# A change to a kernel

A Trainium2 kernel in raw Bass. Each change is traced through the code before it is run; then its result is given, and at the end why.

## The inputs

The reference program's inputs, by name, type and shape:

~~~text
x: float32 [3327, 512]
adj: int32 [3327, 3327]
L0_gnn_w_self: float32 [512, 512]
L0_gnn_w_neigh: float32 [512, 512]
L1_gnn_W: float32 [512, 512]
L1_gnn_a: float32 [256, 1]
L2_gnn_W_lin: float32 [512, 512]
L2_gnn_attn_w: float32 [128]
L3_gnn_W_self: float32 [512, 512]
L3_gnn_b_self: float32 [512]
L3_gnn_W_nb: float32 [512, 512]
L3_gnn_b_nb: float32 [512]
L3_gnn_W_comb: float32 [1024, 512]
L3_gnn_b_comb: float32 [512]
~~~

## The kernel

This version passes the check below. Parts that the changes do not touch are left out, as marked.

~~~python
import concourse.bass as bass
from concourse import mybir
from contextlib import ExitStack
P = 128
N, D = 3327, 512
T = (N + P - 1) // P
NP = T * P
TAIL = N - (T - 1) * P
SPLIT = 120
K = D // P
HALF = NP // 2
CT = 4
CW = CT * P
NCH = (T + CT - 1) // CT
CH = [(0, 7), (7, 6), (13, 7), (20, 6)]
# ... lines 16 to 24 left out
class Chain:
    def __init__(self, eng, sem, per_step=0, step=0):
        self.eng, self.sem, self.at, self.per, self.n = eng, sem, step * per_step, per_step, 0
    def __call__(self, ins):
        self.n += 1
        ins.then_inc(self.sem, 1)
        self.eng.wait_ge(self.sem, self.at + self.n)
    def done(self):
        assert self.n == self.per, (self.n, self.per)
def warm(t):
    return not isinstance(t, int) or t >= 2
def in_pairs(eng, n, body):
    body(0, 0)
    body(1, 1)
    last = n - 2 + n % 2 if n % 2 == 0 else n - 1
    with eng.Fori(2, last - 1, 2) as t:
        body(t, 0)
# ... lines 42 to 47 stand in the diff
            return ctx.enter_context(nc.sbuf_tensor("w_" + name, shape, dt))
        def sem(name):
            return ctx.enter_context(nc.semaphore("w_" + name))
        names = ["L0_gnn_w_self", "L2_gnn_W_lin", "L3_gnn_W_self", "L3_gnn_W_nb"]
        src = {n: sb(n, [P, K, D]) for n in names}
        trans = {n: sb(n + "_t", [P, K, D]) for n in names}
        wneigh = sb("wneigh", [P, K, D])
        comb = sb("comb", [P, 2 * K, D])
# ... lines 56 to 64 left out
        loaded, consts, matrix_done, bank_read, chain = (
            sem("loaded"), sem("consts"), sem("matrix_done"), sem("bank_read"), sem("chain"))
# ... lines 67 to 72 left out
        def _(sp):
            def rows(ap):
                return ap.rearrange("(k p) c -> p k c", p=P)
            for i, n in enumerate(names):
                sp.dma_start(src[n][:], rows(w[n])).then_inc(mat_in[i], 16)
                if i == 0:
                    sp.dma_start(wneigh[:], rows(w["L0_gnn_w_neigh"])).then_inc(loaded, 16)
            sp.dma_start(comb[:], rows(w["L3_gnn_W_comb"])).then_inc(loaded, 16)
# ... lines 81 to 97 left out
        def _(pool):
            pc = Chain(pool, pool_chain)
# ... lines 100 to 104 left out
        def _(pe):
            pe.wait_ge(consts, 1)
            m = 0
            for i, n in enumerate(names):
# ... lines 109 to 119 left out
            for i, n in enumerate(names[2:]):
# ... lines 121 to 138 left out
        def _(dve):
            link = Chain(dve, chain)
# ... lines 141 to 151 left out
            link(nc.vector.reduce_sum(nsum[:], wneigh[:], AX.X))
            for k in range(K):
                last = nc.vector.tensor_scalar(ndiag[:, k, :], ident[:], nsum[:, k:k + 1], None, ALU.mult)
# ... lines 155 to 165 left out
def layer0_block(nc, x, adj, w, scr, ident, adjT, h, scores, degree, hmean, ones):
    H, d = 4, 128
    with ExitStack() as ctx:
# ... lines 169 to 172 left out
        def sem(name):
            return ctx.enter_context(nc.semaphore("l0_" + name))
        rows = [sb(f"rows{i}", [P, HALF], I32) for i in range(2)]
        rows_bf = [sb(f"rows_bf{i}", [P, HALF], BF16) for i in range(2)]
        x0row = sb("x0row", [P, NP])
# ... lines 178 to 183 left out
        xT = sb("xT", [P, K, P])
        x1 = [sb(f"x1{i}", [P, D]) for i in range(2)]
        x1T = sb("x1T", [P, K, P])
        hsum = hmean
        s4 = sb("s4", [P, 4])
        deg2 = [sb(f"deg2_{i}", [P, 2]) for i in range(2)]
# ... lines 190 to 194 left out
        ve = sb("ve", [P, 1])
        sd = sb("sd", [P, 1])
        rstd = sb("rstd", [P, 1])
        tp = [pb(f"tp{i}", [P, 1024], BF16) for i in range(2)]
        p_x, p_y, p_x1, p_h = pb("px", [P, D]), pb("py", [P, D]), pb("px1", [P, D]), pb("ph", [P, D])
        prod = pb("prod", [P, 2 * D])
        consts_in, x0_in, sum_done, prod_ready, score_done = (
            sem("consts_in"), sem("x0_in"), sem("sum_done"), sem("prod_ready"), sem("score_done"))
        pads_zero, last_pad = sem("pads_zero"), sem("last_pad")
        rows_in = [sem(f"rows_in{i}") for i in range(2)]
        x_in = [sem(f"x_in{i}") for i in range(2)]
        ident_ready, chain = sem("ident_ready"), sem("chain")
        conv_done, tp_done, cols_ready = sem("conv_done"), sem("tp_done"), sem("cols_ready")
        px_done, xT_ready, y_done = sem("px_done"), sem("xT_ready"), sem("y_done")
        s_ready, y_read, res_done, var_ready, std_ready, x1_ready = (
            sem("s_ready"), sem("y_read"), sem("res_done"), sem("var_ready"), sem("std_ready"), sem("x1_ready"))
# ... lines 211 to 217 stand in the diff
        tail = (T - 1) * P
        block = ctx.enter_context(nc.Block())
        @block.sync
        def _(sp):
            for dst, src in ((w0, scr["w0t"]), (w1, w["L1_gnn_W"].rearrange("(k p) c -> p k c", p=P)),
                             (avec, w["L1_gnn_a"].rearrange("a b -> (a b)").partition_broadcast(P)),
                             (nrow, scr["nrow"])):
                sp.dma_start(dst[:], src).then_inc(consts_in, 16)
            sp.dma_start(x0row[:, 0:N], scr["x0"][0:N].partition_broadcast(P)).then_inc(x0_in, 16)
            def body(t, b):
                edge = isinstance(t, int) and t == T - 1
                for hf in range(2):
                    width = HALF if hf == 0 else N - HALF
                    at = slice(hf * HALF, hf * HALF + width)
                    if not (isinstance(t, int) and t == 0):
                        sp.wait_ge(rows_free[hf], 2 * t)
                    if edge:
                        sp.wait_ge(last_pad, hf + 1)
                        for lo, hi in ((0, SPLIT), (SPLIT, TAIL)):
                            sp.dma_start(rows[hf][lo:hi, 0:width],
                                         adj[tail + lo:tail + hi, at]).then_inc(rows_in[hf], 16)
                    else:
                        sp.dma_start(rows[hf][:, 0:width], adj_t[t, :, at]).then_inc(rows_in[hf], 16)
                if warm(t):
                    sp.wait_ge(res_done, t - 1)
                if edge:
                    sp.wait_ge(last_pad, 3)
                    for lo, hi in ((0, SPLIT), (SPLIT, TAIL)):
                        sp.dma_start(xin[b][lo:hi, :], x[tail + lo:tail + hi, :]).then_inc(x_in[b], 16)
                else:
                    sp.dma_start(xin[b][:], x_t[t]).then_inc(x_in[b], 16)
            in_pairs(sp, T, body)
        @block.gpsimd
        def _(pool):
            nc.gpsimd.memset(x0row[:, N:NP], 0.0)
            nc.gpsimd.memset(rows[1][:, HALF - 1:HALF], 0).then_inc(pads_zero, 1)
            nc.gpsimd.memset(h[:, :, :, d:d + 1], 1.0)
            nc.gpsimd.memset(hsum[:], 0.0).then_inc(hsum_done, 1)
            def late(t, b):
                pool.wait_ge(x1_ready, t + 1)
                pool.dma_start(x1_t[t], x1[b][:]).then_inc(x1_stored[b], 16)
                pool.wait_ge(h_ready, t + 1)
                pool.wait_ge(hsum_done, t + 1)
                nc.gpsimd.tensor_tensor(hsum[:].rearrange("p (h d) -> p h d", d=d), h[:, t, :, 0:d],
                                        hsum[:].rearrange("p (h d) -> p h d", d=d), ALU.add).then_inc(hsum_done, 1)
            def body(t, b):
                if not (isinstance(t, int) and t == 0):
                    late(t - 1, 1 - b)
            in_pairs(pool, T, body)
            late(T - 1, 1)
            for b in range(2):
                pool.wait_ge(x1_stored[b], 16 * (T // 2))
        @block.tensor
# ... lines 271 to 288 stand in the diff
                for k in range(K):
                    last = nc.tensor.transpose(p_x[:, k * P:(k + 1) * P], xin[b][:, k * P:(k + 1) * P], ident[:])
                last.then_inc(px_done, 1)
            def project0(t):
                pe.wait_ge(xT_ready, t + 1)
                if not (isinstance(t, int) and t == 0):
                    pe.wait_ge(y_read, t)
                for k in range(K):
                    last = nc.tensor.matmul(p_y[:], xT[:, k, :], w0[:, k, :], start=(k == 0), stop=(k == K - 1))
                last.then_inc(y_done, 1)
            def transpose1(t, b):
                pe.wait_ge(x1_ready, t + 1)
                if not (isinstance(t, int) and t == 0):
                    pe.wait_ge(x1T_ready, t)
                for k in range(K):
                    last = nc.tensor.transpose(p_x1[:, k * P:(k + 1) * P], x1[b][:, k * P:(k + 1) * P], ident[:])
                last.then_inc(px1_done, 1)
            def project1(t):
                pe.wait_ge(x1T_ready, t + 1)
                if not (isinstance(t, int) and t == 0):
                    pe.wait_ge(h_ready, t)
# ... lines 310 to 390 stand in the diff
                nc.vector.tensor_tensor(degree[:, bass.ds(t, 1)], deg2[b][:, 0:1], deg2[b][:, 1:2],
                                        ALU.add).then_inc(s_ready, 1)
                dve.wait_ge(s_ready, 2 * t + 1)
                nc.vector.scalar_tensor_tensor(out=s[b][:], in0=degree[:, bass.ds(t, 1)], scalar=1.0, in1=s1[:],
                                               op0=ALU.min, op1=ALU.mult).then_inc(s_ready, 1)
                dve.wait_ge(s_ready, 2 * t + 2)
            def head_scores(t):
                dve.wait_ge(h_ready, t + 1)
                for k in range(2):
                    nc.vector.tensor_tensor(prod[:, k * D:(k + 1) * D].rearrange("p (h d) -> p h d", d=d),
                                            h[:, t, :, 0:d],
                                            avec[:, k * d:(k + 1) * d].unsqueeze(1).to_broadcast([P, H, d]),
                                            ALU.mult).then_inc(prod_ready, 1)
                dve.wait_ge(prod_ready, 2 * t + 2)
                nc.vector.reduce_sum(scores[:, t, 0:2 * H], prod[:].rearrange("p (h d) -> p h d", d=d),
                                     AX.X).then_inc(score_done, 1)
# ... lines 407 to 413 stand in the diff
                    dve.wait_ge(px1_done, t - 1)
                dve.wait_ge(y_done, t + 1)
                if first:
                    dve.wait_ge(consts_in, 64)
                nc.vector.scalar_tensor_tensor(out=res[:], in0=nrow[:], scalar=s[b][:], in1=p_y[:],
                                               op0=ALU.mult, op1=ALU.add).then_inc(y_read, 1)
                dve.wait_ge(y_read, t + 1)
                nc.vector.scalar_tensor_tensor(out=res[:], in0=res[:], scalar=0.0, in1=xin[b][:],
                                               op0=ALU.max, op1=ALU.add).then_inc(res_done, 1)
                dve.wait_ge(res_done, t + 1)
                link(nc.vector.bn_stats(st[:], res[:]))
# ... lines 425 to 448 stand in the diff
        self.ident, self.h, self.scores, self.extra, self.mean = ident, h, scores, extra, mean
        self.rho_rows = rho_rows
        self.x_in_t = x_old.rearrange("(t p) c -> t p c", p=P)
        self.x_out_t = x_new.rearrange("(t p) c -> t p c", p=P)
        self.parts = [(i, min(P, H * T - i)) for i in range(0, H * T, P)]
        sb, sem = self.sb, self.sem
        self.Bj, self.qj, self.rho = sb("Bj", [P, T, H]), sb("qj", [P, T, H]), sb("rho", [P, H, T])
# ... lines 456 to 461 left out
        self.sm, self.nm, self.ss, self.var, self.rstd, self.shift = (
            sb(n, [P, 1]) for n in ("sm", "nm", "ss", "var", "rstd", "shift"))
        (self.smax_ready, self.smax_all_ready, self.args_ready, self.exps_ready, self.rhoT_done,
         self.rhoT_out, self.rho_stored, self.hB_ready, self.chain, self.const_ready) = (
            sem(n) for n in ("smax_ready", "smax_all_ready", "args_ready", "exps_ready", "rhoT_done",
                             "rhoT_out", "rho_stored", "hB_ready", "chain", "const_ready"))
        self.x_in = [sem(f"x_in{i}") for i in range(2)]
        self.x_out = [sem(f"x_out{i}") for i in range(2)]
        (self.den_ready, self.rden_ready, self.z_ready, self.elu_ready, self.sum_ready, self.r_ready,
         self.var_ready, self.rstd_ready, self.tile_done, self.act_chain) = (
            sem(n) for n in ("den_ready", "rden_ready", "z_ready", "elu_ready", "sum_ready", "r_ready",
                             "var_ready", "rstd_ready", "tile_done", "act_chain"))
    def sb(self, name, shape, dt=F32):
        return self.ctx.enter_context(self.nc.sbuf_tensor(self.tag + name, shape, dt))
    def sem(self, name):
        return self.ctx.enter_context(self.nc.semaphore(self.tag + name))
    def vector_factors(self, dve):
        nc, H, scores = self.nc, self.H, self.scores
        link = Chain(dve, self.chain)
# ... lines 481 to 488 left out
        link(nc.vector.tensor_tensor(sj, sj, top, ALU.subtract))
        nc.vector.tensor_scalar(si, si, 1.0 - SLOPE, 60.0, ALU.mult, ALU.min)
        nc.vector.tensor_scalar(sj, sj, -75.0, None, ALU.max).then_inc(self.args_ready, 1)
    def vector_rho(self, dve, bank):
        for i, (r0, n) in enumerate(self.parts):
# ... lines 494 to 497 left out
    def tensor_rho(self, pe, bank):
        pe.wait_ge(self.exps_ready, 3)
        flat = self.rho[:].rearrange("p h t -> p (h t)")
        for i, (r0, n) in enumerate(self.parts):
# ... lines 502 to 504 left out
    def sync_rho(self, sp):
        sp.wait_ge(self.rhoT_out, len(self.parts))
        for i, (r0, n) in enumerate(self.parts):
            sp.dma_start(self.rho_rows[r0:r0 + n, :], self.rl[0:n, i * P:(i + 1) * P]).then_inc(self.rho_stored, 16)
        sp.wait_ge(self.rho_stored, 16 * len(self.parts))
    def scalar_exps(self, act):
        nc, H, scores = self.nc, self.H, self.scores
        act.wait_ge(self.args_ready, 1)
        nc.scalar.activation(self.qj[:], scores[:, :, H:2 * H], ACT.Exp, scale=SLOPE - 1.0).then_inc(self.exps_ready, 1)
# ... lines 514 to 516 left out
    def pool_scale(self, pool):
        nc, H, d, h = self.nc, self.H, self.d, self.h
        pool.wait_ge(self.smax_ready, 1)
        nc.gpsimd.partition_all_reduce(self.smax_all[:], self.smax[:], P,
                                       bass.bass_isa.ReduceOp.max).then_inc(self.smax_all_ready, 1)
        pool.wait_ge(self.exps_ready, 3)
        def scale(t, b):
            nc.gpsimd.tensor_tensor(h[:, t, :, :], h[:, t, :, :],
                                    self.Bj[:, t, :].unsqueeze(2).to_broadcast([P, H, d + 1]),
                                    ALU.mult).then_inc(self.hB_ready, 1)
        in_pairs(pool, T, scale)
        pool.wait_ge(self.const_ready, 1)
    def pool_denominators(self, pool, att, c):
# ... lines 530 to 532 left out
        nc.gpsimd.tensor_tensor(den, den, self.extra[:, bass.ds(CT * c, width)].unsqueeze(2).to_broadcast([P, width, H]),
# ... lines 534 to 539 left out
    def pool_tile(self, pool, att, c, i):
# ... lines 541 to 545 left out
        ins = nc.gpsimd.tensor_tensor(z[:].rearrange("p (h d) -> p h d", d=d), att[:, i, :, 0:d],
                                      self.rden[:, i, :].unsqueeze(2).to_broadcast([P, H, d]), ALU.mult)
        if self.mean is not None:
            nc.gpsimd.tensor_tensor(e[:], self.mean[:], self.extra[:, bass.ds(n, 1)].to_broadcast([P, D]),
                                    ALU.mult).then_inc(self.z_ready, 1)
# ... lines 551 to 562 left out
        pool.wait_ge(self.var_ready, n + 1)
        nc.gpsimd.tensor_tensor(self.rstd[:], self.var[:], self.mhalf[:], ALU.pow).then_inc(self.rstd_ready, 1)
    def scalar_tile(self, act, c, i):
# ... lines 566 to 568 left out
        link = Chain(act, self.act_chain, 4, n)
# ... lines 570 to 572 left out
        if self.mean is not None:
# ... lines 574 to 577 left out
            nc.scalar.activation(e[:], e[:], ACT.Relu, scale=-1.0, bias=1.0).then_inc(self.elu_ready, 1)
        act.wait_ge(self.r_ready, n + 1)
        link(nc.scalar.activation(z[:], x[:], ACT.Copy, accum_out=self.sm[:]))
        link(nc.scalar.mul(self.nm[:], self.sm[:], -1.0 / D))
        link(nc.scalar.activation(z[:], x[:], ACT.Square, bias=self.nm[:], accum_out=self.ss[:]))
        nc.scalar.activation(self.var[:], self.ss[:], ACT.Identity, bias=self.epsc[:],
                             scale=1.0 / D).then_inc(self.var_ready, 1)
        act.wait_ge(self.rstd_ready, n + 1)
        link(nc.scalar.activation(self.shift[:], self.nm[:], ACT.Identity, scale=self.rstd[:]))
        nc.scalar.activation(x[:], x[:], ACT.Identity, bias=self.shift[:], scale=self.rstd[:]).then_inc(self.tile_done, 1)
        act.wait_ge(self.tile_done, n + 1)
        act.dma_start(self.x_out_t[n], x[:]).then_inc(self.x_out[b], 16)
        link.done()
# ... lines 591 to 595 left out
def attention1_block(nc, scr, ident, adjT, h, scores, empty, hmean):
    H, d = 4, 128
    SUB = 2
    S = T // SUB
    banks = [(0, 3), (3, 1)]
    with ExitStack() as ctx:
        A = Attention(nc, ctx, "a1_", H, scr["x1"], scr["x2"], scr["rho"], ident, h, scores, empty, hmean)
# ... lines 603 to 612 left out
        def _(sp):
            A.sync_rho(sp)
            def chunk(c, cb):
                w = chunk_tiles(c)
                for head in range(H):
                    if not (isinstance(c, int) and c == 0 and head < 2):
                        sp.wait_ge(w_ready, S * (H * c + head - 1))
                    sp.dma_start(rho_b[head % 2][:, 0:w * P],
                                 scr["rho"][bass.ds(head * T + CT * c, w), :].rearrange("a b -> (a b)")
# ... lines 622 to 625 left out
        def _(dve):
            A.vector_factors(dve)
            A.vector_rho(dve, p_rho)
            def chunk(c, cb):
                w = chunk_tiles(c) * P
                for head in range(H):
                    dve.wait_ge(rho_in[head % 2], 32 * c + 16 * (head // 2) + 16)
                    def step(s, b):
# ... lines 634 to 637 left out
                        for k in range(SUB):
                            last = nc.vector.scalar_tensor_tensor(
                                out=wgt[b][:, k, 0:w], in0=rho_b[head % 2][:, 0:w],
                                scalar=A.qj[:, bass.ds(SUB * s + k, 1), head],
                                in1=adjT[:, bass.ds(SUB * s + k, 1), bass.ds(CW * c, w)].rearrange("p a c -> p (a c)"),
                                op0=ALU.max, op1=ALU.mult)
                        last.then_inc(w_ready, 1)
                    in_pairs(dve, S, step)
            in_pairs(dve, NCH, chunk)
        @block.tensor
        def _(pe):
            A.tensor_rho(pe, p_rho)
            def chunk(c, cb):
                w = chunk_tiles(c)
                for head in range(H):
                    bank = acc[head % 2]
                    def step(s, b):
# ... lines 655 to 657 left out
                        first, end = isinstance(s, int) and s == 0, isinstance(s, int) and s == S - 1
                        if isinstance(c, int) and c == 0 and head == 0:
                            pe.wait_ge(A.hB_ready, SUB * (s + 1))
                        if first and not (isinstance(c, int) and c == 0 and head < 2):
                            pe.wait_ge(att_ready, H * c + head - 1)
                        for k in range(SUB):
                            for m, (i0, cnt) in enumerate(banks):
                                for i in range(i0, min(i0 + cnt, w)):
                                    last = nc.tensor.matmul(
                                        bank[m][:, (i - i0) * (d + 1):(i - i0 + 1) * (d + 1)],
                                        wgt[b][:, k, i * P:(i + 1) * P],
                                        h[:, bass.ds(SUB * s + k, 1), head, :].rearrange("p a c -> p (a c)"),
                                        start=first and k == 0 and i == i0, stop=end and k == SUB - 1,
                                        skip_group_check=True)
                        last.then_inc(w_used, 1)
                    in_pairs(pe, S, step)
            in_pairs(pe, NCH, chunk)
        @block.gpsimd
        def _(pool):
# ... lines 677 to 682 left out
            in_pairs(pool, NCH, chunk)
        @block.scalar
        def _(act):
            A.scalar_exps(act)
            def chunk(c, cb):
                w = chunk_tiles(c)
                for head in range(H):
                    act.wait_ge(w_used, S * (H * c + head + 1))
                    for m, (i0, cnt) in enumerate(banks):
                        cnt = min(i0 + cnt, w) - i0
                        if cnt > 0:
                            last = nc.scalar.copy(att[cb][:, i0:i0 + cnt, head, :],
# ... lines 695 to 698 left out
            in_pairs(act, NCH, chunk)
# ... lines 700 to 702 left out
def attention2_block(nc, scr, ident, adjT, h, scores, padrow):
    H, d = 8, 64
    Q = 4
    with ExitStack() as ctx:
        A = Attention(nc, ctx, "a2_", H, scr["x2"], scr["x3"], scr["rho"], ident, h, scores, padrow, None)
# ... lines 708 to 710 left out
        sums = A.sb("sums", [P, 3, CW])
# ... lines 712 to 719 left out
        def _(sp):
            A.sync_rho(sp)
            by_head = scr["rho"].rearrange("(h t) p -> h (t p)", h=H)
            def chunk(c, cb):
                w = chunk_tiles(c) * P
                for q in range(2):
                    if not (isinstance(c, int) and c == 0):
                        sp.wait_ge(w_ready, T * (2 * c + q - 1))
                    sp.dma_start(rho_b[q][:, :, 0:w],
                                 by_head[q * Q:(q + 1) * Q, bass.ds(CW * c, w)].partition_broadcast(P)
# ... lines 730 to 733 left out
        def _(dve):
            A.vector_factors(dve)
            A.vector_rho(dve, back[0])
            def chunk(c, cb):
                w = chunk_tiles(c) * P
                for q in range(2):
                    dve.wait_ge(rho_in[q], 16 * c + 16)
                    def step(j, b):
# ... lines 742 to 744 left out
                        for k in range(Q):
                            last = nc.vector.scalar_tensor_tensor(
                                out=wgt[b][:, k, 0:w], in0=rho_b[q][:, k, 0:w],
                                scalar=A.qj[:, bass.ds(j, 1), q * Q + k],
# ... lines 749 to 841 left out
def project2_block(nc, scr, attn_w, ident, h, scores):
    H, d = 8, 64
    with ExitStack() as ctx:
# ... lines 845 to 848 left out
        def sem(name):
            return ctx.enter_context(nc.semaphore("p2_" + name))
        w2 = sb("w2", [P, K, D])
        avec = sb("avec", [P, 2 * d])
        prod = sb("prod", [P, 2 * D])
        xin = [sb(f"xin{i}", [P, D]) for i in range(2)]
        xT = [sb(f"xT{i}", [P, K, P]) for i in range(2)]
        p_x, p_h = ([pb(f"{n}{i}") for i in range(2)] for n in ("px", "ph"))
        consts_in, px_done, xT_ready, h_done, h_ready, prod_ready, score_done = (
            sem("consts_in"), sem("px_done"), sem("xT_ready"), sem("h_done"), sem("h_ready"),
# ... lines 859 to 863 left out
        def _(sp):
            sp.dma_start(w2[:], scr["w2t"]).then_inc(consts_in, 16)
            sp.dma_start(avec[:], attn_w.partition_broadcast(P)).then_inc(consts_in, 16)
            def body(t, b):
                if warm(t):
                    sp.wait_ge(px_done, t - 1)
                sp.dma_start(xin[b][:], x_t[t]).then_inc(x_in[b], 16)
# ... lines 871 to 875 left out
        def _(pe):
            pe.wait_ge(consts_in, 32)
            def transposes(t, b):
                pe.wait_ge(x_in[b], 8 * (t - b) + 16)
                if warm(t):
                    pe.wait_ge(xT_ready, t - 1)
                for k in range(K):
                    last = nc.tensor.transpose(p_x[b][:, k * P:(k + 1) * P], xin[b][:, k * P:(k + 1) * P], ident[:])
                last.then_inc(px_done, 1)
            def project(t, b):
                pe.wait_ge(xT_ready, t + 1)
# ... lines 887 to 891 left out
            def body(t, b):
                transposes(t, b)
                if not (isinstance(t, int) and t == 0):
                    project(t - 1, 1 - b)
# ... lines 896 to 898 left out
        def _(dve):
            def body(t, b):
                dve.wait_ge(px_done, t + 1)
                if warm(t):
                    dve.wait_ge(h_done, t - 1)
                nc.vector.tensor_copy(xT[b][:].rearrange("p k c -> p (k c)"), p_x[b][:]).then_inc(xT_ready, 1)
                if warm(t):
                    head_scores(t - 2)
            def head_scores(t):
                dve.wait_ge(h_ready, t + 1)
                for k in range(2):
                    nc.vector.tensor_tensor(prod[:, k * D:(k + 1) * D].rearrange("p (h d) -> p h d", d=d),
                                            h[:, t, :, 0:d],
                                            avec[:, k * d:(k + 1) * d].unsqueeze(1).to_broadcast([P, H, d]),
                                            ALU.mult).then_inc(prod_ready, 1)
                dve.wait_ge(prod_ready, 2 * t + 2)
                nc.vector.reduce_sum(scores[:, t, 0:2 * H], prod[:].rearrange("p (h d) -> p h d", d=d),
                                     AX.X).then_inc(score_done, 1)
                dve.wait_ge(score_done, t + 1)
# ... lines 918 to 922 left out
        def _(act):
            def body(t, b):
                act.wait_ge(h_done, t + 1)
                nc.scalar.copy(h[:, t, :, 0:d], p_h[b][:].rearrange("p (h d) -> p h d", d=d)).then_inc(h_ready, 1)
            in_pairs(act, T, body)
def layer3_block(nc, out, scr, ident, adjT, degree):
    with ExitStack() as ctx:
# ... lines 930 to 933 left out
        def sem(name):
            return ctx.enter_context(nc.semaphore("l3_" + name))
# ... lines 936 to 938 left out
        with ExitStack() as c2:
            def sb2(name, shape, dt=F32):
                return c2.enter_context(nc.sbuf_tensor("l3_" + name, shape, dt))
# ... lines 942 to 944 left out
            xT = [sb2(f"xT{i}", [P, K, P]) for i in range(2)]
            zt = [sb2(f"zt{i}", [P, D]) for i in range(2)]
            r1, r2 = sb2("r1", [P, D]), sb2("r2", [P, D])
            p_x, p_z, p_y = ([pb(f"{n}{i}", c2) for i in range(2)] for n in ("px", "pz", "py"))
            consts_in, px_done, xT_ready, zy_done, z_ready, y_ready, r1_ready, mid_ready, r2_ready = (
                sem("consts_in"), sem("px_done"), sem("xT_ready"), sem("zy_done"), sem("z_ready"),
# ... lines 951 to 956 left out
            def _(sp):
# ... lines 958 to 960 left out
                def body(t, b):
                    if warm(t):
                        sp.wait_ge(px_done, t - 1)
                    sp.dma_start(xin[b][:], x_t[t]).then_inc(x_in[b], 16)
# ... lines 965 to 967 left out
                def body(t, b):
                    pool.wait_ge(z_ready, t + 1)
                    pool.dma_start(z_t[t], zt[b][:]).then_inc(z_out[b], 16)
# ... lines 971 to 974 left out
            def _(pe):
                pe.wait_ge(consts_in, 48)
                def transposes(t, b):
                    pe.wait_ge(x_in[b], 8 * (t - b) + 16)
                    if warm(t):
                        pe.wait_ge(xT_ready, t - 1)
                    for k in range(K):
                        last = nc.tensor.transpose(p_x[b][:, k * P:(k + 1) * P], xin[b][:, k * P:(k + 1) * P], ident[:])
                    last.then_inc(px_done, 1)
                def project(t, b):
                    pe.wait_ge(xT_ready, t + 1)
# ... lines 986 to 992 left out
                def body(t, b):
                    transposes(t, b)
                    if not (isinstance(t, int) and t == 0):
                        project(t - 1, 1 - b)
# ... lines 997 to 999 left out
            def _(act):
                def body(t, b):
                    act.wait_ge(px_done, t + 1)
                    if warm(t):
                        act.wait_ge(zy_done, t - 1)
                    nc.scalar.copy(xT[b][:].rearrange("p k c -> p (k c)"), p_x[b][:]).then_inc(xT_ready, 1)
                    if not (isinstance(t, int) and t == 0):
                        high(t - 1, 1 - b)
                def high(t, b):
                    act.wait_ge(zy_done, t + 1)
                    nc.scalar.copy(parts[:, t, 0, :], p_y[b][:]).then_inc(hi_ready, 1)
# ... lines 1011 to 1015 left out
                def body(t, b):
                    dve.wait_ge(hi_ready, t + 1)
                    if warm(t):
                        dve.wait_ge(z_out[b], 8 * (t - b))
                    nc.vector.tensor_tensor(zt[b][:], p_z[b][:], bias[:], ALU.add).then_inc(z_ready, 1)
                    nc.vector.tensor_tensor(r1[:], p_y[b][:], parts[:, t, 0, :], ALU.subtract).then_inc(r1_ready, 1)
                    dve.wait_ge(r1_ready, t + 1)
                    nc.vector.tensor_copy(parts[:, t, 1, :], r1[:]).then_inc(mid_ready, 1)
                    dve.wait_ge(mid_ready, t + 1)
                    nc.vector.tensor_tensor(r2[:], r1[:], parts[:, t, 1, :], ALU.subtract).then_inc(r2_ready, 1)
                    dve.wait_ge(r2_ready, t + 1)
                    nc.vector.tensor_copy(parts[:, t, 2, :], r2[:])
# ... lines 1028 to 1031 left out
        res = sb("res", [P, D])
        o = [sb(f"o{i}", [P, D]) for i in range(2)]
        rdeg = sb("rdeg", [P, T])
        st, mv, ve, sd, rstd = sb("st", [P, 6]), sb("mv", [P, 2]), sb("ve", [P, 1]), sb("sd", [P, 1]), sb("rstd", [P, 1])
        spacer = sb("spacer", [P, 1])
        acc = [pb(f"acc{i}") for i in range(2)]
        cols_ready, sum_done, chain, acc_read, var_ready, std_ready, o_ready, xz_used, chain0, res_ready = (
            sem("cols_ready"), sem("sum_done"), sem("chain"), sem("acc_read"), sem("var_ready"),
            sem("std_ready"), sem("o_ready"), sem("xz_used"), sem("chain0"), sem("res_ready"))
# ... lines 1041 to 1054 left out
            def body(t, b):
                if warm(t):
                    sp.wait_ge(res_ready, t - 1)
                sp.dma_start(xin[b][:], x_t[t]).then_inc(in_[b], 16)
                sp.dma_start(zin[b][:], z_t[t]).then_inc(in_[b], 16)
                if warm(t):
                    store(t - 2, b)
# ... lines 1062 to 1067 left out
        def _(act):
            def convert(t, b):
                if warm(t):
                    act.wait_ge(sum_done, t - 1)
                nc.scalar.copy(cols[b][:], adjT[:, :, bass.ds(t * P, P)]).then_inc(cols_ready, 1)
            def root(t):
                act.wait_ge(var_ready, t + 1)
                nc.scalar.activation(sd[:], ve[:], ACT.Sqrt).then_inc(std_ready, 1)
            def body(t, b):
                convert(t, b)
                if warm(t):
                    root(t - 2)
# ... lines 1080 to 1083 left out
        def _(pe):
            def body(t, b):
                pe.wait_ge(cols_ready, t + 1)
                if warm(t):
                    pe.wait_ge(acc_read, t - 1)
                for j in range(T):
                    for p in range(3):
                        last = nc.tensor.matmul(acc[b][:], cols[b][:, j, :], parts[:, j, p, :],
                                                start=(j == 0 and p == 0), stop=(j == T - 1 and p == 2))
                last.then_inc(sum_done, 1)
            in_pairs(pe, T, body)
        @block.vector
        def _(dve):
# ... lines 1097 to 1099 left out
            def body(t, b):
                link = Chain(dve, chain, 3, t)
                dve.wait_ge(sum_done, t + 1)
                dve.wait_ge(in_[b], 16 * (t - b) + 32)
                if not (isinstance(t, int) and t == 0):
                    dve.wait_ge(o_ready, t)
                nc.vector.scalar_tensor_tensor(out=res[:], in0=acc[b][:], scalar=rdeg[:, bass.ds(t, 1)], in1=zin[b][:],
                                               op0=ALU.mult, op1=ALU.add).then_inc(acc_read, 1)
                dve.wait_ge(acc_read, t + 1)
                nc.vector.scalar_tensor_tensor(out=res[:], in0=res[:], scalar=0.0, in1=xin[b][:],
                                               op0=ALU.max, op1=ALU.add).then_inc(res_ready, 1)
                dve.wait_ge(res_ready, t + 1)
                link(nc.vector.bn_stats(st[:], res[:]))
                nc.vector.memset(spacer[:], 0.0)
                link(nc.vector.bn_aggr(mv[:], st[:]))
                nc.vector.tensor_scalar(ve[:], mv[:, 1:2], EPS, None, ALU.add).then_inc(var_ready, 1)
                dve.wait_ge(std_ready, t + 1)
                link(nc.vector.reciprocal(rstd[:], sd[:]))
                if warm(t):
                    dve.wait_ge(o_out[b], 8 * (t - b))
                nc.vector.tensor_scalar(o[b][:], res[:], mv[:, 0:1], rstd[:], ALU.subtract,
                                        ALU.mult).then_inc(o_ready, 1)
                link.done()
            in_pairs(dve, T, body)
def build(nc, w, out):
# ... lines 1125 to 1131 left out
    with ExitStack() as ctx:
# ... lines 1133 to 1140 left out
        adjT = sb("adjT", [P, T, NP], U8)
        with ExitStack() as c2:
            hbuf = c2.enter_context(nc.sbuf_tensor("hbuf", [P, T * (D + 8)], F32))
            scores = c2.enter_context(nc.sbuf_tensor("scores", [P, T, 16], F32))
# ... lines 1145 to 1180 left out
~~~

## The check

Each version is built for the chip and then run in the instruction-level simulator with its race detector on. The run must end, and the outputs must be finite and agree with the reference within bounds. A version can fail by a data race, a semaphore race, a deadlock, NaN or inf, wrong values, a read of memory that it has not written, or a refusal by the build. The simulator fills memory that was never written with NaN and refuses most reads of bytes that still belong to an earlier tile. The race detector takes semaphore waits and drains, with what follows from them, as order. Queue order serves between TensorE's matmuls and transposes, except in the row-tile case below; on another engine it does not order a compute instruction's write after an earlier compute instruction's read, whatever the distance. It also counts as data races, when nothing orders them, two engines on one PSUM bank and 32-partition quadrant, reads included; two matmuls from different row tiles of one tiling mode into one bank and quadrant; and two Pool instructions in which different Q7 cores both read or both write the same 16 partitions, the cores being counted from each operand's start partition. A wait on an engine's compute instruction covers its earlier compute instructions. Most reads of SBUF or PSUM bytes last written under another tensor's name are refused, padding included.

## Change 1, to the kernel above

~~~diff
--- before.py
+++ after.py
@@ -42,6 +42,16 @@
         body(t + 1, 1)
     for t in range(last, n):
         body(t, t % 2)
+def skewed(eng, body):
+    for j in range(-2, 2):
+        body(j, j % 2)
+    with eng.Fori(2, T - 5, 2) as j:
+        body(j, 0)
+        body(j + 1, 1)
+    for j in range(T - 4, T + 1):
+        body(j, j % 2)
+def exists(t):
+    return not isinstance(t, int) or 0 <= t < T
 def weights_block(nc, w, scr, ident, ones):
     with ExitStack() as ctx:
         def sb(name, shape, dt=F32):
@@ -211,7 +221,7 @@
         px1_done, x1T_ready, h_done, h_ready = sem("px1_done"), sem("x1T_ready"), sem("h_done"), sem("h_ready")
         rows_free = [sem(f"rows_free{i}") for i in range(2)]
         x1_stored = [sem(f"x1_stored{i}") for i in range(2)]
-        hsum_done, hmean_done = sem("hsum_done"), sem("hmean_done")
+        hsum_done, hmean_done, rstd_ready = sem("hsum_done"), sem("hmean_done"), sem("rstd_ready")
         adj_t = adj[0:(T - 1) * P, :].rearrange("(t p) c -> t p c", p=P)
         x_t = x[0:(T - 1) * P, :].rearrange("(t p) c -> t p c", p=P)
         x1_t = scr["x1"].rearrange("(t p) c -> t p c", p=P)
@@ -271,18 +281,17 @@
         def _(pe):
             pe.wait_ge(consts_in, 64)
             pe.wait_ge(ident_ready, 1)
-            def early(t, b):
-                for c, (j0, n) in enumerate(CH):
-                    hf = c // 2
-                    if c % 2 == 0:
-                        pe.wait_ge(conv_done, 2 * t + hf + 1)
+            def columns(t, hf):
+                pe.wait_ge(conv_done, 2 * t + hf + 1)
+                for c in (2 * hf, 2 * hf + 1):
                     if c >= 2 or not (isinstance(t, int) and t == 0):
                         pe.wait_ge(cols_ready, 4 * t + c - 1)
-                    for i in range(n):
-                        o = (j0 + i) * P - hf * HALF
+                    for i in range(CH[c][1]):
+                        o = (CH[c][0] + i) * P - hf * HALF
                         last = nc.tensor.transpose(tp[c % 2][:, i * P:(i + 1) * P],
                                                    rows_bf[hf][:, o:o + P], identb[:])
                     last.then_inc(tp_done, 1)
+            def transpose0(t, b):
                 pe.wait_ge(x_in[b], 8 * (t - b) + 16 + (16 if isinstance(t, int) and t == T - 1 else 0))
                 if not (isinstance(t, int) and t == 0):
                     pe.wait_ge(xT_ready, t)
@@ -310,81 +319,102 @@
                 for k in range(K):
                     last = nc.tensor.matmul(p_h[:], x1T[:, k, :], w1[:, k, :], start=(k == 0), stop=(k == K - 1))
                 last.then_inc(h_done, 1)
-            def body(t, b):
-                early(t, b)
-                first = isinstance(t, int) and t == 0
-                if not first:
-                    transpose1(t - 1, 1 - b)
-                project0(t)
-                if not first:
-                    project1(t - 1)
-            in_pairs(pe, T, body)
-            transpose1(T - 1, 1)
-            project1(T - 1)
+            def body(j, b):
+                if exists(j + 1):
+                    columns(j + 1, 0)
+                if exists(j - 1):
+                    transpose1(j - 1, 1 - b)
+                if exists(j):
+                    project0(j)
+                if exists(j + 1):
+                    columns(j + 1, 1)
+                    transpose0(j + 1, 1 - b)
+                if exists(j - 1):
+                    project1(j - 1)
+            skewed(pe, body)
             pe.wait_ge(hsum_done, T + 1)
             nc.tensor.matmul(p_y[:], ones[:], hsum[:], start=True, stop=True).then_inc(hmean_done, 1)
         @block.scalar
         def _(act):
-            def late(t):
-                act.wait_ge(var_ready, t + 1)
-                nc.scalar.activation(sd[:], ve[:], ACT.Sqrt).then_inc(std_ready, 1)
+            def convert(t, b, hf):
+                edge = 16 if isinstance(t, int) and t == T - 1 else 0
+                act.wait_ge(rows_in[hf], 16 * t + 16 + edge)
+                if not (isinstance(t, int) and t == 0):
+                    act.wait_ge(tp_done, 4 * (t - 1) + 2 * (hf + 1))
+                elif hf == 0:
+                    act.wait_ge(pads_zero, 1)
+                if hf == 0 and warm(t):
+                    act.wait_ge(s_ready, 2 * (t - 1))
+                nc.scalar.activation(rows_bf[hf][:], rows[hf][:], ACT.Copy,
+                                     accum_out=deg2[b][:, hf:hf + 1]).then_inc(conv_done, 1)
+            def release(t, hf):
+                act.wait_ge(conv_done, 2 * t + hf + 1)
+                act.sem_inc(rows_free[hf], 1)
+            def columns(t, hf):
+                for c in (2 * hf, 2 * hf + 1):
+                    act.wait_ge(tp_done, 4 * t + c + 1)
+                    j0, n = CH[c]
+                    nc.scalar.copy(adjT[:, j0:j0 + n, bass.ds(t * P, P)],
+                                   tp[c % 2][:, 0:n * P].rearrange("p (n c) -> p n c", c=P)).then_inc(cols_ready, 1)
+            def turned0(t):
+                act.wait_ge(px_done, t + 1)
+                if not (isinstance(t, int) and t == 0):
+                    act.wait_ge(y_done, t)
+                nc.scalar.copy(xT[:].rearrange("p k c -> p (k c)"), p_x[:]).then_inc(xT_ready, 1)
+            def turned1(t):
                 act.wait_ge(px1_done, t + 1)
                 if not (isinstance(t, int) and t == 0):
                     act.wait_ge(h_done, t)
                 nc.scalar.copy(x1T[:].rearrange("p k c -> p (k c)"), p_x1[:]).then_inc(x1T_ready, 1)
+            def root(t):
+                act.wait_ge(var_ready, t + 1)
+                nc.scalar.activation(sd[:], ve[:], ACT.Sqrt).then_inc(std_ready, 1)
+            def projected(t):
                 act.wait_ge(h_done, t + 1)
                 nc.scalar.copy(h[:, t, :, 0:d], p_h[:].rearrange("p (h d) -> p h d", d=d)).then_inc(h_ready, 1)
-            def body(t, b):
-                first = isinstance(t, int) and t == 0
-                for hf in range(2):
-                    edge = 16 if isinstance(t, int) and t == T - 1 else 0
-                    act.wait_ge(rows_in[hf], 16 * t + 16 + edge)
-                    if not first:
-                        act.wait_ge(tp_done, 4 * (t - 1) + 2 * (hf + 1))
-                    elif hf == 0:
-                        act.wait_ge(pads_zero, 1)
-                    if hf == 0 and warm(t):
-                        act.wait_ge(s_ready, 2 * (t - 1))
-                    nc.scalar.activation(rows_bf[hf][:], rows[hf][:], ACT.Copy,
-                                         accum_out=deg2[b][:, hf:hf + 1]).then_inc(conv_done, 1)
-                    act.wait_ge(conv_done, 2 * t + hf + 1)
-                    act.sem_inc(rows_free[hf], 1)
-                for c, (j0, n) in enumerate(CH):
-                    act.wait_ge(tp_done, 4 * t + c + 1)
-                    nc.scalar.copy(adjT[:, j0:j0 + n, bass.ds(t * P, P)],
-                                   tp[c % 2][:, 0:n * P].rearrange("p (n c) -> p n c", c=P)).then_inc(cols_ready, 1)
-                act.wait_ge(px_done, t + 1)
-                if not first:
-                    act.wait_ge(y_done, t)
-                nc.scalar.copy(xT[:].rearrange("p k c -> p (k c)"), p_x[:]).then_inc(xT_ready, 1)
-                if not first:
-                    late(t - 1)
-            in_pairs(act, T, body)
-            late(T - 1)
+            def body(j, b):
+                if exists(j + 2):
+                    convert(j + 2, b, 0)
+                    release(j + 2, 0)
+                if exists(j + 1):
+                    columns(j + 1, 0)
+                if exists(j - 1):
+                    turned1(j - 1)
+                if exists(j + 2):
+                    convert(j + 2, b, 1)
+                    release(j + 2, 1)
+                if exists(j + 1):
+                    columns(j + 1, 1)
+                if exists(j):
+                    root(j)
+                if exists(j + 1):
+                    turned0(j + 1)
+                if exists(j - 1):
+                    projected(j - 1)
+            skewed(act, body)
             act.wait_ge(hmean_done, 1)
             nc.scalar.mul(hmean[:], p_y[:], 1.0 / N)
         @block.vector
         def _(dve):
             nc.vector.tensor_copy(identb[:], ident[:]).then_inc(ident_ready, 1)
-            def sums(t):
-                for hf in range(2):
-                    edge = 16 if isinstance(t, int) and t == T - 1 else 0
-                    dve.wait_ge(rows_in[hf], 16 * t + 16 + edge)
-                    if isinstance(t, int) and t == 0:
-                        dve.wait_ge(pads_zero, 1)
-                        dve.wait_ge(x0_in, 16)
-                    for k in range(2):
-                        if k == 1:
-                            dve.wait_ge(sum_done, 4 * t + 2 * hf + 1)
-                        nc.vector.scalar_tensor_tensor(
-                            out=prod[:, 0:HALF // 2], in0=rows[hf][:, k * HALF // 2:(k + 1) * HALF // 2], scalar=1.0,
-                            in1=x0row[:, (2 * hf + k) * HALF // 2:(2 * hf + k + 1) * HALF // 2],
-                            op0=ALU.mult, op1=ALU.mult, accum_out=s4[:, 2 * hf + k:2 * hf + k + 1]).then_inc(sum_done, 1)
-                    dve.wait_ge(sum_done, 4 * t + 2 * hf + 2)
-                    dve.sem_inc(rows_free[hf], 1)
-                    if isinstance(t, int) and t == T - 2:
-                        dve.wait_ge(conv_done, 2 * t + hf + 1)
-                        nc.vector.memset(rows[hf][96:P, :], 0).then_inc(last_pad, 1)
+            def sums(t, hf):
+                edge = 16 if isinstance(t, int) and t == T - 1 else 0
+                dve.wait_ge(rows_in[hf], 16 * t + 16 + edge)
+                if isinstance(t, int) and t == 0:
+                    dve.wait_ge(pads_zero, 1)
+                    dve.wait_ge(x0_in, 16)
+                for k in range(2):
+                    if k == 1:
+                        dve.wait_ge(sum_done, 4 * t + 2 * hf + 1)
+                    nc.vector.scalar_tensor_tensor(
+                        out=prod[:, 0:HALF // 2], in0=rows[hf][:, k * HALF // 2:(k + 1) * HALF // 2], scalar=1.0,
+                        in1=x0row[:, (2 * hf + k) * HALF // 2:(2 * hf + k + 1) * HALF // 2],
+                        op0=ALU.mult, op1=ALU.mult, accum_out=s4[:, 2 * hf + k:2 * hf + k + 1]).then_inc(sum_done, 1)
+                dve.wait_ge(sum_done, 4 * t + 2 * hf + 2)
+                dve.sem_inc(rows_free[hf], 1)
+                if isinstance(t, int) and t == T - 2:
+                    dve.wait_ge(conv_done, 2 * t + hf + 1)
+                    nc.vector.memset(rows[hf][96:P, :], 0).then_inc(last_pad, 1)
             def degrees(t, b):
                 dve.wait_ge(conv_done, 2 * t + 2)
                 nc.vector.reduce_sum(s1[:], s4[:], AX.X)
@@ -407,7 +437,7 @@
                 dve.wait_ge(score_done, t + 1)
             def norm(t, b):
                 first = isinstance(t, int) and t == 0
-                link = Chain(dve, chain, 3, t)
+                link = Chain(dve, chain, 2, t)
                 res = x1[b]
                 if warm(t):
                     dve.wait_ge(x1_stored[b], 8 * (t - b))
@@ -425,24 +455,30 @@
                 nc.vector.memset(spacer[:], 0.0)
                 link(nc.vector.bn_aggr(mv[:], st[:]))
                 nc.vector.tensor_scalar(ve[:], mv[:, 1:2], EPS, None, ALU.add).then_inc(var_ready, 1)
+                link.done()
+            def scale(t, b):
+                res = x1[b]
                 dve.wait_ge(std_ready, t + 1)
-                link(nc.vector.reciprocal(rstd[:], sd[:]))
+                nc.vector.reciprocal(rstd[:], sd[:]).then_inc(rstd_ready, 1)
+                dve.wait_ge(rstd_ready, t + 1)
                 nc.vector.tensor_scalar(x1[b][:], res[:], mv[:, 0:1], rstd[:], ALU.subtract,
                                         ALU.mult).then_inc(x1_ready, 1)
-                link.done()
-            def body(t, b):
-                sums(t)
-                degrees(t, b)
-                if warm(t):
-                    head_scores(t - 2)
-                if not (isinstance(t, int) and t == 0):
-                    norm(t - 1, 1 - b)
-                if isinstance(t, int) and t == T - 2:
+            def body(j, b):
+                if exists(j + 2):
+                    sums(j + 2, 0)
+                if exists(j - 2):
+                    head_scores(j - 2)
+                if exists(j + 2):
+                    sums(j + 2, 1)
+                if exists(j):
+                    norm(j, b)
+                if exists(j + 2):
+                    degrees(j + 2, b)
+                if exists(j):
+                    scale(j, b)
+                if isinstance(j, int) and j == T - 3:
                     nc.vector.memset(xin[1][96:P, :], 0.0).then_inc(last_pad, 1)
-            in_pairs(dve, T, body)
-            head_scores(T - 2)
-            norm(T - 1, 1)
-            head_scores(T - 1)
+            skewed(dve, body)
 class Attention:
     def __init__(self, nc, ctx, tag, H, x_old, x_new, rho_rows, ident, h, scores, extra, mean):
         self.nc, self.ctx, self.tag, self.H, self.d = nc, ctx, tag, H, D // H
~~~

### Trace

1. Diff in order.
   - `skewed` and `exists` are new helpers.
   - Semaphore `rstd_ready` is added in layer 0.
   - PE `early` splits into `columns(t, hf)` (banks `tp`, `rows_bf`, `conv_done`, `cols_ready`, `tp_done`) and `transpose0` (`p_x`, `xin`), driven by a new `body(j, b)`.
   - ACT splits into `convert`, `release`, `columns`, `turned0`, `turned1`, `root`, `projected`.
   - DVE `sums` takes `hf`; `Chain` goes from 3 to 2 per step; `norm` loses its end to `scale`.
   - The DVE body is skewed, and the three tail calls after `in_pairs` are removed.

2. Range of `skewed`. N = 3327 gives T = 26. The prologue runs j = -2, -1, 0, 1. `Fori(2, T - 5, 2)` is 2, 4, ..., 20, which with `j + 1` covers 2..21. The epilogue `range(T - 4, T + 1)` is 22..26. So j covers -2..26 once each, and Python's `j % 2` gives 0, 1 for -2, -1. Inside the loop j+2 is at most 23 and j-2 at least 0, so `exists` returning True there is sound. The int tests for t == 0 fall on j = -2 (j+2), -1 (j+1), 0 (j) and 1 (j-1), all ints. T-2 = 24 falls on j = 22, and T-1 = 25 on j = 23 or later, also ints.

3. Does PE `columns` agree with ACT? At j = 10, PE `columns(11, 0)` waits `conv_done` 23, given by `convert(11, 0)` at j = 9. It waits `cols_ready` 43 and 44, given by ACT `columns(10, 1)` at j = 9. ACT `convert(12, 0)` waits `tp_done` 46, which is exactly PE `columns(11, 0)`. ACT `convert(12, 1)` waits `tp_done` 48, which is PE `columns(11, 1)`; that waits `cols_ready` 45 and 46 from ACT `columns(11, 0)`, placed before `convert(12, 1)`. No cycle arises here.

4. Is there a cycle through PE's other work at j = 10? `transpose1(9)` needs `x1_ready` 10, from DVE `scale(9)` at step 9, which needs `std_ready` 10 from ACT `root(9)` at step 9. `project0(10)` needs `xT_ready` 11 (`turned0(10)`, step 9) and `y_read` 10 (`norm(9)`, step 9). `transpose0(11)` needs `xT_ready` 11. `project1(9)` needs `x1T_ready` 10 from `turned1(9)`, which ACT issues after `columns(11, 0)` and which waits only on `transpose1(9)` and `h_done` 9. These all progress.

5. ACT against DVE at j = 10. DVE `norm(10)` waits `y_done` 11, from PE `project0(10)`. DVE `degrees(12)` waits `conv_done` 26, from `convert(12, 1)`, ahead of `root(10)` in ACT's queue. `root(10)` waits `var_ready` 11, from `norm(10)`, ahead of `degrees`. `scale(10)` then waits `std_ready` 11. `convert(12, 0)` waits `s_ready` 22, set by `degrees(10)` at step 8. No cycle.

6. SP loads. The x load of tile t waits `res_done` t-1, from `norm(t-2)`, and `rows(t+1)` is queued behind it. DVE `sums(12, 0)` at j = 10 needs SP past the x load of tile 11, hence `res_done` 10, from `norm(9)` at step 9. At the edge, rows of tile 25 wait `last_pad` 1 and 2 from `sums(24, hf)` at j = 22. Its x load waits `last_pad` 3, incremented at `j == T - 3`, j = 23, and `transpose0(25)` comes at j = 24. These are met.

7. Is the memset of `xin[1]` at j = 23 ordered after its readers? `norm(23)` waited `y_done` 24, which covers `transpose0(23)` on PE, and `norm(23)`'s own read is behind `res_done` 24. Ordered.

8. Statistics buffers. Does `bn_aggr` of `norm(11)` overwrite `mv` while `scale(10)` reads it? Between them `sums(13, 0)` waits `sum_done`, and that wait covers earlier DVE work. At j = 24 and 25, without `sums`, `head_scores` waits `prod_ready` and `score_done` before `norm`. The chain now has two links, `bn_stats` and `bn_aggr`, and base 2t; `link.done()` holds. `rstd` is waited at t+1. `root(11)` writes `sd` after `var_ready` 12, behind `reciprocal` of tile 10.

9. Rings and banks. `s[b]` of tile 12 is written in `degrees(12)` after `norm(10)` read it and waited `y_read`. `deg2[b]` is covered by the `s_ready` wait. `x1[b]` in `norm(10)` waits `px1_done` 9 (`transpose1(8)`) and the store. `prod` is touched by DVE only; `head_scores` ends with `dve.wait_ge(score_done, t + 1)` and `sums` with its `sum_done` wait, so writes do not cross. The Trainium skill's PSUM page makes two engines in one bank and quadrant a collision; `tp`, `p_x`, `p_y`, `p_x1` and `p_h` each pass between engines through semaphore waits, so none is seen.

10. Removed tail calls. The old DVE code ended with `head_scores(T - 2)`, `norm(T - 1, 1)` and `head_scores(T - 1)`. Does the skewed body replace all three? `norm(25)` and `scale(25)` run at j = 25. `head_scores(24)` runs at j = 26 through `if exists(j - 2)`. `head_scores(25)` would need j = 27, but `range(T - 4, T + 1)` stops at 26, and after `skewed(dve, body)` the next line is `class Attention`. Tile 25 is therefore never scored.

11. Consequence. `reduce_sum(scores[:, t, 0:2 * H], ...)` is the only printed writer of `scores` in layer 0, so `scores[:, 25, 0:8]` stays unwritten. Nothing waits on `score_done` at 26 in printed code, so the block ends quietly. `attention1_block` then reads it: `scalar_exps` uses `scores[:, :, H:2 * H]` over all 26 tiles, and `vector_factors` subtracts in place and forms maxima over its views. `scores` is allocated in `build` for this phase; whether an unseen line fills it is not shown, and the old code had no need of it. The second projection writes `scores` only after this first attention.

12. Other tails: PE `project1(25)` and ACT `projected(25)` run at j = 26, so `h_ready` reaches 26, the pool's `hsum_done` 27, and the mean matmul completes.

13. Weighing. Synchronisation of the new skew holds in every place traced. The certain fault on every schedule is the missing `head_scores(25)`: the first attention reads score columns that no instruction wrote. It is met first as a read of unwritten memory; NaN spreading from it is the nearest other label. The forecast is failure by the unwritten read.

Verdict before the run: it reads memory that it has not written, or goes out of bounds (chance of passing: 3 in 100).

### Result

The version read memory that it had not written, or went out of bounds.

~~~text
RuntimeError: Attempt to read data for sbuf tensor scores (id: 32) accessed memory that's partially uninitialized
~~~

## Trying a fix

Steps 10 and 11 already found it. The tensor `scores` in the message is the one whose slice `scores[:, 25, 0:8]` no call writes, hence "partially uninitialized". The repair must supply `head_scores(25)` on DVE; a call after `skewed(dve, body)` does so without adding a step to PE or ACT.

~~~diff
--- before.py
+++ after.py
@@ -480,4 +480,5 @@
                     nc.vector.memset(xin[1][96:P, :], 0.0).then_inc(last_pad, 1)
             skewed(dve, body)
+            head_scores(T - 1)
 class Attention:
     def __init__(self, nc, ctx, tag, H, x_old, x_new, rho_rows, ident, h, scores, extra, mean):
~~~

The added call waits `h_ready` 26, which ACT `projected(25)` gives at j = 26 without needing DVE again. It then waits `prod_ready` 52 and `score_done` 26, the next counts after `head_scores(24)`, whose last wait also frees `prod`. All 26 score slices are then written. The remaining risk is a fault in a later layer that the early refusal hid; the trace and a second pass over the buffers show none. Chance of passing: 91 in 100.

The patched version passed the check.

The run confirms that scoring tile 25 before the first attention removes the refusal, and that the rest of the skew passes with it; the patched version was not run on a chip. The patch cures the fault and gives up no part of the change: like the removed code, it scores the last tile after the loop. Ending the last range of `skewed` at `T + 2` would be another place, with `exists` guarding the other calls.

## Why change 1 failed

The rule is the check's: for most reads, those of `scores` here included, memory must be written before it is read. Before the change, the call `head_scores(T - 1)` after `in_pairs(dve, T, body)` wrote the last tile's columns.

A chip would be harmed too (not run): by the code, tile 25's attention factors would come from whatever bytes lay there.

The trace in hindsight. The forecast of the trace was right. Step 10 decided it, by setting the three removed tail calls against the j range, and step 11 carried that to the read in the first attention. Step 11's "forms maxima over its views" rests on left-out lines, though the printed `scores[:, :, H:2 * H]` is enough for the finding. Its doubt whether an unseen line fills `scores` is settled by the message. The patched version passed with the rest of the skew unchanged, so the orders of steps 3 to 9 satisfy the checker; that pass settles nothing about a chip.

To carry over. When a loop is software-pipelined with several tile offsets, check for each stage that the last j minus its offset reaches the last tile, or that calls after the loop make up what is missing, and set every removed tail call against that range.
